# A change to a kernel

A Trainium2 kernel in raw Bass. Each change is traced through the code before it is run; then its result is given, and at the end why.

## The inputs

The reference program's inputs, by name, type and shape:

~~~text
x: float32 [1250, 512]
src: int32 [20000]
dst: int32 [20000]
edge_attr_8: float32 [20000, 8]
edge_type_2: int32 [20000]
edge_weight: float32 [20000]
L0_gnn_weight: float32 [512, 512]
L0_gnn_bias: float32 [512]
L1_gnn_basis1: float32 [30, 512, 512]
L1_gnn_att1: float32 [2, 30]
L1_gnn_gate_w1: float32 [2, 512, 1]
L1_gnn_root1: float32 [512, 512]
L1_gnn_bias1: float32 [512]
L1_gnn_basis2: float32 [30, 512, 512]
L1_gnn_att2: float32 [2, 30]
L1_gnn_gate_w2: float32 [2, 512, 1]
L1_gnn_root2: float32 [512, 512]
L1_gnn_bias2: float32 [512]
L2_gnn_W: float32 [512, 512]
L2_gnn_b: float32 [512]
L3_gnn_Wq: float32 [512, 512]
L3_gnn_bq: float32 [512]
L3_gnn_Wk: float32 [512, 512]
L3_gnn_bk: float32 [512]
L3_gnn_Wv: float32 [512, 512]
L3_gnn_bv: float32 [512]
L3_gnn_Wo: float32 [512, 512]
L3_gnn_bo: float32 [512]
~~~

## The kernel

This version passes the check below. Parts that the changes do not touch are left out, as marked.

~~~python
from contextlib import ExitStack
import concourse.bass as bass
from concourse import mybir
F32 = mybir.dt.float32
F16 = mybir.dt.float16
BF16 = mybir.dt.bfloat16
I32 = mybir.dt.int32
ALU = mybir.AluOpType
ACT = mybir.ActivationFunctionType
AX = mybir.AxisListType
P = 128
NODES = 1250
NT = -(-NODES // P)
NN = NT * P
D = 512
FT = D // P
EDGES = 20000
EC = 125
CH = EDGES // EC
HALF = CH // 2
HEADS = 8
DK = D // HEADS
BASES = 30
BJ = BASES * FT
RELS = 2
EPS = 1e-5
CW = 32
TT = NN // CW
MA = 4
MH = CW * MA
# ... lines 31 to 36 left out
RB = 256
# ... lines 38 to 49 left out
ZF = 40
ZS = 2
ZE = 14
ZB = 16
def gnn_resnorm(nc, a, out):
    ctx = ExitStack()
    with ctx:
        def sb(name, shape, dt):
            return ctx.enter_context(nc.sbuf_tensor(name, shape, dt))
        def sem(name):
            return ctx.enter_context(nc.semaphore(name))
        def dram(name, shape, dt):
            return nc.dram_tensor(name, shape, dt, kind="Internal").ap()
        bias_d = dram("bias_d", (DUMP + GC * P, HEADS), F32)
        w_d = [dram(f"w_d{i}", (RELS * FT, P, 2, D), F16) for i in range(2)]
        tab_d = dram("tab_d", (1, TT), I32)
        key_d = dram("key_d", (1, EDGES), F32)
        max_d = dram("max_d", (QUADS, NT * 4, P), F16)
        XX = sb("XX", [P, NT * D + FT * NN], F32)
        X = XX[:, 0:NT * D].rearrange("p (k f) -> p k f", k=NT)
        XT = XX[:, NT * D:].rearrange("p (f n) -> p f n", f=FT)
        R1 = sb("R1", [P, 2 * NT * NN], F16)
        R2 = sb("R2", [P, NT * NN], F32)
        R3 = sb("R3", [P, RELS * FT * NN], F32)
        W = sb("W", [P, 3, FT, D], F32)
        ident = sb("ident", [P, P], F32)
        ident16 = sb("ident16", [P, P], F16)
        ones = sb("ones", [P, P], F32)
        ones16 = sb("ones16", [P, P], F16)
        b16 = sb("b16", [P, 2, D], F16)
        attbd = sb("attbd", [P, 2, RELS, FT], F32)
        stat = sb("stat", [P, 16], F32)
        gw16 = sb("gw16", [P, 2, 2, FT, RELS], F16)
        gate = sb("gate", [P, NT, RELS], F32)
        qkb = sb("qkb", [DK, 2, HEADS], F32)
        w_b = W[:, :, :, :].rearrange("p a b c -> p (a b c)")
        r1 = R1[:, :]
        r1f = R1[:, :].bitcast(F32)
        r2 = R2[:, :]
# ... lines 89 to 95 stand in the diff
        assert HOTS * NN // 2 + 4 * NN <= RELS * FT * NN
        o = 0
        def in_w(n):
            nonlocal o
            o += n
            assert o <= 3 * FT * D
            return w_b[:, o - n:o]
        ah = [in_w(NN) for b in range(2)]
        al = [in_w(NN // 2).bitcast(F16) for b in range(2)]
        key = in_w(CH)
        base = in_w(TT).rearrange("p (t u) -> p t u", u=4)
        iota16 = in_w(NN // 2).bitcast(F16)
        tab = in_w(TT)[0:1, :].bitcast(I32)
        assert o >= 2 * FT * D
        zero = in_w(NN)
        more = zero.bitcast(F16).rearrange("p (s r) -> p s r", s=MORE)
        o = 0
        def tmp(n):
            nonlocal o
            o += n
            assert o <= NT * NN
            return r1f[:, o - n:o]
        src_i = tmp(CH).bitcast(I32)
        dst_i = tmp(CH).bitcast(I32)
        typ_i = tmp(CH).bitcast(I32)
        wgt = tmp(CH)
        dcm_i = tmp(2 * EC).bitcast(I32).rearrange("p (g e) -> p g e", g=2)
        dcm = tmp(2 * EC).rearrange("p (g e) -> p g e", g=2)
        ext = tmp(4)
        diag4 = tmp(4 * HALF).rearrange("p (q c) -> p q c", q=4)
        crow = tmp(4 * HALF)
        ramp = tmp(CH)
        inside = tmp(CH)
        cond = tmp(CH)
        val = tmp(CH)
        bound = tmp(2)
        lohi = tmp(2)
        tabi = tmp(3).bitcast(I32)
        upper = tmp(TT)
        attin = tmp(2 * RELS)
        jmask = tmp(FT)
        jp = tmp(2)
        jpi = tmp(2).bitcast(I32)
        visits = tmp(1)
        rowf = tmp(CH)
        parts_i = tmp(CH).bitcast(I32)
        parts = tmp(CH)
        part_col = tmp(CH)
        over = tmp(CH)
# ... lines 145 to 155 stand in the diff
        SUP = r3[:, 0:NT * D].bitcast(F16).rearrange("p (q k f) -> p q k f", q=2, k=NT)
        Z = r3.bitcast(F16).rearrange("p (r q k f) -> p r q k f", r=RELS, q=2, k=NT)
        basis = [region[:, at:at + 8 * D].rearrange("p (s t n) -> p s t n", s=2, t=4)
                 for region, at in ((r3, NT * D), (r2, 8 * D))]
        wst = [region[:, at:at + 4 * D].bitcast(F16).rearrange("p (g h q n) -> p g h q n", g=2, q=2, h=2)
               for region, at in ((w_b, 0), (r2, 16 * D))]
        def whole(at):
            return r2[:, at:at + FT * D].rearrange("p (f n) -> p f n", f=FT)
        SPLITS = [(whole(0), 2), (whole(2 * FT * D), 2), (whole(3 * FT * D), 0), (whole(4 * FT * D), 1),
                  (whole(0), 2), (whole(FT * D), 0)]
        o = 5 * FT * D
        HT = r2[:, o:o + D]
        o += D
        bhl = r2[:, o:o + BC * HEADS].bitcast(F16).rearrange("p (c m) -> p c m", c=BC)
        o += BC * HEADS
        bramp = r2[:, o:o + GC * EC // 2].bitcast(F16)
        BM = r2[:, 0:GC * BC * EC // 2].bitcast(F16).rearrange("p (c e) -> p c e", c=BC)
        BMW = r2[:, GC * BC * EC // 2:GC * BC * EC].bitcast(F16).rearrange("p (c e) -> p c e", c=BC)
        BK = r2[:, FT * D:FT * D + 2 * BC * EC].rearrange("p (s n) -> p s n", s=2)
        o = FT * D
        def tmp2(n):
            nonlocal o
            o += n
            assert o <= 2 * FT * D
            return r2[:, o - n:o]
        bsrc_c = tmp2(2 * EC).bitcast(I32).rearrange("p (g e) -> p g e", g=2)
        bdst_c = tmp2(2 * EC).bitcast(I32).rearrange("p (g e) -> p g e", g=2)
        bsrc_t = tmp2(CH).bitcast(I32)
        bdst_t = tmp2(CH).bitcast(I32)
        bsf = tmp2(2 * EC).rearrange("p (g e) -> p g e", g=2)
        bdf = tmp2(2 * EC).rearrange("p (g e) -> p g e", g=2)
        btf = tmp2(CH)
        o = 2 * HEADS * NN // 2 + NN // 2 + RB
        def kept(n):
            nonlocal o
            o += n
            assert o <= NT * NN
            return r2[:, o - n:o]
        attr = kept(CH * HEADS).rearrange("p (c h) -> p c h", h=HEADS)
# ... lines 195 to 212 left out
        def halves(region, slot, n):
            return region[0:n, slot * HEADS * NN // 2:(slot + 1) * HEADS * NN // 2].bitcast(F16).rearrange(
                "p (h n) -> p h n", h=HEADS)
        QHH = halves(r2, 0, P)
        QL = halves(r2, 1, DK + 1)
        KHL = halves(r3, 0, P)
# ... lines 219 to 224 left out
        mxT = r1f[:, o1 + 160:o1 + 160 + P].bitcast(F16).rearrange("p (q n) -> p q n", q=QUADS)
# ... lines 226 to 233 left out
        junk = r2[:, o2:o2 + NN // 2].bitcast(F16)
        negative = r2[0:DK, o2 + NN // 2 + P:o2 + NN // 2 + P + DK // 2].bitcast(F16)
# ... lines 236 to 242 left out
        PS = ctx.enter_context(nc.psum_tensor("PS", [P, 8, 512], F32))
# ... lines 244 to 256 left out
        own_made = sem("own_made")
# ... lines 258 to 260 left out
        built = sem("built")
        evicted = sem("evicted")
        stored = [sem(f"stored{j}") for j in range(4)]
        a_built = sem("a_built")
# ... lines 265 to 267 left out
        x_pad = sem("x_pad")
# ... lines 269 to 358 left out
        def tile_ranges(eng, t4):
            ap = tab[:, bass.ds(t4 * 4, 4)]
# ... lines 361 to 390 left out
        def TURNED(i):
            return PS[:, 2 * (i % 3):2 * (i % 3) + 2, :].rearrange("p a b -> p (a b)").bitcast(F16)
# ... lines 393 to 401 left out
        def _(sp):
# ... lines 403 to 405 left out
            sp.dma_start(typ_i, a["type_t"]).then_inc(edges_in, 16)
            sp.dma_start(wgt, a["weight_t"]).then_inc(edges_in, 16)
            for i in range(2):
                sp.dma_start(attin[0:BJ, RELS * i:RELS * (i + 1)], a[f"att{i + 1}_r"]).then_inc(edges_in, 16)
                sp.dma_start(gw[:, i, :, :], a[f"gate_w{i + 1}_t"].rearrange("p (t r) -> p t r", r=RELS)).then_inc(
                    edges_in, 16)
            sp.dma_start(qkb[:, 0, :], a["bq_t"]).then_inc(edges_in, 16)
            sp.dma_start(qkb[:, 1, :], a["bk_t"]).then_inc(edges_in, 16)
            sp.wait_ge(brow_zero, 1)
            for n, name in enumerate(BIASES):
                sp.dma_start(brow[32 * (n % 4):32 * (n % 4) + 2, n // 4, :],
                             a[name].rearrange("(u n) -> u n", u=1).broadcast_to([2, D])).then_inc(edges_in, 16)
            sp.wait_ge(tab_out, 1)
            sp.dma_start(tab_d[0, :].rearrange("(t k) -> t k", k=1), tabi[0:TT, 0:1]).then_inc(tab_out, 16)
            sp.wait_ge(tab_out, 17)
            sp.dma_start(tab, tab_d).then_inc(tab_in, 16)
            for t in range(TT):
                k, j = divmod(t, 4)
                if j == 0 and k >= 2:
                    sp.wait_ge(a0_made, k - 1)
                sp.wait_ge(evicted, t + 3)
                for r in range(RELS):
                    sp.dma_start(CT[32 * j:32 * j + 32, r, k, :], stage16[32 * r:32 * r + 32, j, 0:NN]).then_inc(
                        stored[j], 16)
                sp.dma_start(al[k % 2][32 * j:32 * j + 32, :], stage16[64:96, j, 0:NN]).then_inc(stored[j], 16)
                sp.dma_start(ah[k % 2][32 * j:32 * j + 32, :], stage[96:128, j, :]).then_inc(stored[j], 16)
            def load_basis(m):
                layer, s = divmod(m, MIXES)
                sp.dma_start(basis[layer][:, m % 2, :, :].rearrange("p c n -> p (c n)"),
                             a[f"basis{layer + 1}_s"][s]).then_inc(basis_in[m % 2], 16)
            def mixed(m):
                if m % MIXES < MIXES - 2:
                    sp.wait_ge(w_done, m + 1)
                    load_basis(m + 2)
            def weights_in(layer):
                for r in range(RELS):
                    for q in range(2):
                        sp.dma_start(W16[:, r, q, :, :],
                                     w_d[layer][FT * r:FT * (r + 1), :, q, :].rearrange("j p n -> p j n")).then_inc(
                                         w_in[layer], 16)
            def load_whole(n, name):
                sp.dma_start(SPLITS[n][0].rearrange("p t n -> p (t n)"), a[name]).then_inc(late_in[n], 16)
            sp.wait_ge(a_built, 1)
            for k in range(0, NT - 1, 3):
                sp.dma_start(X[:, k:k + 3, :], a["x"][k * P:(k + 3) * P, :].rearrange("(k p) f -> p k f", p=P)).then_inc(
                    x_in[k // 3], 16)
            sp.wait_ge(zero_out, 16 * ZS)
            sp.dma_start(W0.rearrange("p t n -> p (t n)"), a["W0"]).then_inc(w0_in, 16)
            sp.wait_ge(x_pad, 1)
            sp.dma_start(X[0:LAST, NT - 1, :], a["x"][(NT - 1) * P:NODES, :]).then_inc(x_in[3], 16)
            for j in range(4):
                sp.wait_ge(stored[j], 64 * (NT + 1))
            for m in range(2):
                load_basis(m)
            for m in range(MIXES):
                mixed(m)
            sp.wait_ge(a0_made, NT)
            sp.wait_ge(w_stored, 64 * MIXES // 2)
            weights_in(0)
            sp.wait_ge(o_done, NT)
            load_whole(0, "root1")
            sp.dma_start(bdst_c[0:HALF, :, :], a["dst_c"].rearrange("(g c) e -> c g e", g=2)).then_inc(b_in, 16)
            sp.dma_start(bsrc_c[0:HALF, :, :], a["src_c"].rearrange("(g c) e -> c g e", g=2)).then_inc(b_in, 16)
            sp.dma_start(bdst_t, a["dst_t"]).then_inc(b_in, 16)
            sp.dma_start(bsrc_t, a["src_t"]).then_inc(b_in, 16)
            sp.dma_start(attr, a["attr_t"]).then_inc(b_in, 16)
            for m in range(2):
                load_basis(MIXES + m)
            sp.wait_ge(keyc_made, 1)
            sp.dma_start(key_d[0, :].rearrange("(g c e) -> c g e", g=2, e=EC), bdf[0:HALF, :, :]).then_inc(key_out, 16)
            sp.wait_ge(key_out, 16)
            sp.wait_ge(bkey_made, 1)
            def load_keys(b):
                sp.dma_start(BK[:, b % 2, :],
                             key_d[:, b * BC * EC:(b + 1) * BC * EC].broadcast_to([P, BC * EC])).then_inc(
                                 k_in[b % 2], 16)
            for b in range(2):
                load_keys(b)
            for i in range(NT):
                sp.wait_ge(bm_made, i + 1)
                load_keys(i + 2)
                if i < 8:
                    for m in range(4):
                        mixed(MIXES + 4 * i + m)
            sp.wait_ge(w_stored, 64 * MIXES)
# ... lines 491 to 535 left out
                sp.wait_ge(x_made, 3 * NT + i + 1)
                sp.dma_start(out[i * P:i * P + n, :], X[0:n, i, :]).then_inc(out_sem, 16)
            sp.wait_ge(out_sem, 16 * NT)
        @block.gpsimd
        def _(pool):
            pool.memset(brow, 0.0).then_inc(brow_zero, 1)
            pool.iota(iota16, [[1, NN]], base=0, channel_multiplier=0,
                      allow_small_or_imprecise_dtypes=True).then_inc(const, 1)
            pool.iota(pidx[:, :], [[0, 1]], base=0, channel_multiplier=1,
                      allow_small_or_imprecise_dtypes=True).then_inc(const, 1)
            pool.iota(jpi[:, 0:1], [[0, 1]], base=0, channel_multiplier=1).then_inc(const, 1)
            pool.memset(ident[:, :], 0.0).then_inc(const, 1)
            pool.memset(ident16[:, :], 0.0).then_inc(const, 1)
            pool.memset(upper[:, :], 1.0).then_inc(const, 1)
            pool.memset(ones[:, :], 1.0).then_inc(const, 1)
            pool.memset(ones16[:, :], 1.0).then_inc(const, 1)
            pool.memset(eps, EPS).then_inc(const, 1)
            pool.wait_ge(const, 9)
            for m in (ident, ident16):
                pool.affine_select(out=m[:, :], in_=m[:, :], compare_op=ALU.not_equal, fill=1.0,
                                   base=0, pattern=[[-1, P]], channel_multiplier=1).then_inc(const, 1)
            pool.affine_select(out=upper, in_=upper, compare_op=ALU.is_ge, fill=0.0,
                               base=0, pattern=[[1, TT]], channel_multiplier=-1).then_inc(const, 1)
            pool.memset(zero, 0.0).then_inc(zero_made, 1)
            pool.wait_ge(zero_made, 1)
            def zeros(n):
                cells = bias_d[0:DUMP, :].rearrange("(n p s) h -> n p (s h)", n=ZF, p=P)
                if n < ZS:
                    pool.dma_start(cells[n].rearrange("p (a b) -> p a b", b=NN),
                                   zero.rearrange("p (u n) -> p u n", u=1).broadcast_to([P, 2, NN])).then_inc(
                                       zero_out, 16)
                else:
                    pool.dma_start(cells[n], cells[0]).then_inc(zero_out, 16)
            for n in range(ZS):
                zeros(n)
            pool.wait_ge(zero_out, 16 * ZS)
            for n in range(ZS, ZE):
                zeros(n)
            for k in range(NT):
                pool.wait_ge(built, 4 * k + 3)
                for n in range(ZE + ZB * k // NT, ZE + ZB * (k + 1) // NT):
                    zeros(n)
            pool.wait_ge(a_built, 1)
            pool.memset(X[:, NT - 1, :], 0.0).then_inc(x_pad, 1)
            pool.wait_ge(o_done, NT)
            pool.wait_ge(w_in[0], 16 * 4)
            for n in range(ZE + ZB, ZF):
                zeros(n)
            pool.iota(bramp, [[-1, GC * EC]], base=GC * EC, channel_multiplier=0,
                      allow_small_or_imprecise_dtypes=True).then_inc(bramp_made, 1)
            pool.wait_ge(zero_out, 16 * ZF)
            for b in range(BATCHES):
                if b == BATCHES - 1:
                    pool.wait_ge(loops_out, NT)
                    pool.memset(KH[DK:DK + 1, :, :], MSCALE).then_inc(kone_made, 1)
                pool.wait_ge(bsl_made, b + 1)
                for c in range(b * BC, (b + 1) * BC):
                    if c and c % GC == 0:
                        pool.wait_ge(scattered, 16 * c)
                    pool.indirect_dma_start(bias_d, bass.IndirectOffsetOnAxis(ap=idx[0:EC, c:c + 1], axis=0),
                                            attr[0:EC, c, :], None, bounds_check=DUMP + GC * P - 1, oob_is_err=True,
                                            compute_op=ALU.add).then_inc(scattered, 16)
        CONST = 12
        EDGE_LOADS = 11 + len(BIASES)
        @block.vector
        def _(dve):
            V = nc.vector
            chain = [0]
            def step(ins):
                chain[0] += 1
                ins.then_inc(vs, 1)
                dve.wait_ge(vs, chain[0])
            dve.sem_inc(more_made, CH)
            dve.wait_ge(const, CONST)
            dve.wait_ge(edges_in, 16 * EDGE_LOADS)
            step(V.tensor_copy(dcm[0:HALF, :, :], dcm_i[0:HALF, :, :]))
            V.tensor_reduce(ext[0:HALF, 0:2], dcm[0:HALF, :, :], AX.X, ALU.min)
            step(V.tensor_reduce(ext[0:HALF, 2:4], dcm[0:HALF, :, :], AX.X, ALU.max))
            for q in range(4):
                ins = V.tensor_scalar(diag4[0:HALF, q, :], ident[0:HALF, 0:HALF], ext[0:HALF, q:q + 1], None, ALU.mult)
            ins.then_inc(ready, 1)
            step(V.tensor_scalar(flat(base[0:EC, :, :]), iota16[0:EC, 0:TT], float(NN), None, ALU.mult))
            V.tensor_scalar(bound[0:TT, 0:1], pidx[0:TT, :], float(CW), None, ALU.mult)
            step(V.tensor_scalar(bound[0:TT, 1:2], pidx[0:TT, :], float(CW), float(CW - 1), ALU.mult, ALU.add))
            step(V.tensor_scalar(ramp[0:TT, :], iota16[0:TT, 0:CH], -1.0, float(CH), ALU.mult, ALU.add))
            dve.wait_ge(ext_t, 1)
            step(V.tensor_copy(crow[0:TT, :], mm_out(0, 4 * HALF, TT)))
            step(V.tensor_scalar(inside[0:TT, :], crow[0:TT, 0:CH], bound[0:TT, 1:2], None, ALU.is_le))
            step(V.scalar_tensor_tensor(cond[0:TT, :], crow[0:TT, CH:2 * CH], bound[0:TT, 0:1], inside[0:TT, :],
                                        ALU.is_ge, ALU.mult))
            step(V.tensor_tensor(val[0:TT, :], cond[0:TT, :], ramp[0:TT, :], ALU.mult))
            step(V.tensor_reduce(lohi[0:TT, 0:1], val[0:TT, :], AX.X, ALU.max))
            step(V.tensor_scalar(lohi[0:TT, 0:1], lohi[0:TT, 0:1], -1.0, float(CH), ALU.mult, ALU.add))
            step(V.tensor_scalar(lohi[0:TT, 0:1], lohi[0:TT, 0:1], float(CH - FIXED - 1), None, ALU.min))
            step(V.tensor_scalar(ramp[0:TT, :], iota16[0:TT, 0:CH], 1.0, None, ALU.add))
            step(V.tensor_tensor(val[0:TT, :], cond[0:TT, :], ramp[0:TT, :], ALU.mult))
            step(V.tensor_reduce(lohi[0:TT, 1:2], val[0:TT, :], AX.X, ALU.max))
            step(V.scalar_tensor_tensor(lohi[0:TT, 1:2], lohi[0:TT, 0:1], float(FIXED + 1), lohi[0:TT, 1:2], ALU.add, ALU.max))
            V.scalar_tensor_tensor(visits[0:TT, :], lohi[0:TT, 1:2], -float(FIXED), lohi[0:TT, 0:1], ALU.add,
                                   ALU.subtract).then_inc(ready, 1)
            step(V.tensor_copy(rowf[0:EC, :], src_i[0:EC, :]))
            dve.wait_ge(ext_t, 2)
            step(V.tensor_tensor(bound[0:TT, 0:1], PS[0:TT, 3, 0:1], lohi[0:TT, 1:2], ALU.subtract))
            step(V.tensor_scalar(bound[0:TT, 0:1], bound[0:TT, 0:1], float(CH), None, ALU.add))
            V.tensor_copy(tabi[0:TT, 0:1], bound[0:TT, 0:1])
            V.tensor_copy(tabi[0:TT, 1:2], lohi[0:TT, 0:1])
            step(V.tensor_copy(tabi[0:TT, 2:3], visits[0:TT, :]))
            for k in range(2):
                step(V.tensor_scalar(tabi[0:TT, 0:1], tabi[0:TT, 0:1], 8, None, ALU.logical_shift_left))
                step(V.tensor_tensor(tabi[0:TT, 0:1], tabi[0:TT, 0:1], tabi[0:TT, k + 1:k + 2], ALU.bitwise_or))
            V.tensor_copy(inside[0:TT, 0:1], visits[0:TT, :]).then_inc(tab_out, 1)
            step(V.tensor_copy(part_col[0:EC, :], dst_i[0:EC, :]))
            step(V.tensor_scalar(parts_i[0:EC, :], part_col[0:EC, :], 1.0 / CW, None, ALU.mult))
            step(V.tensor_copy(parts[0:EC, :], parts_i[0:EC, :]))
            step(V.scalar_tensor_tensor(part_col[0:EC, :], parts[0:EC, :], -float(CW), part_col[0:EC, :], ALU.mult,
                                        ALU.add))
            for test, by in ((ALU.is_lt, -1.0), (ALU.is_ge, 1.0)):
                edge = 0.0 if by < 0 else float(CW)
                step(V.tensor_scalar(over[0:EC, :], part_col[0:EC, :], edge, by, test, ALU.mult))
                step(V.tensor_tensor(parts[0:EC, :], parts[0:EC, :], over[0:EC, :], ALU.add))
# ... lines 656 to 675 stand in the diff
            step(V.tensor_copy(jp[:, 0:1], jpi[:, 1:2]))
            step(V.tensor_scalar(jmask, iota16[:, 0:FT], jp[:, 0:1], None, ALU.is_equal))
            for i in range(2 * RELS):
                V.tensor_scalar(attbd[0:BJ, i // RELS, i % RELS, :], jmask[0:BJ, :], attin[0:BJ, i:i + 1],
                                None, ALU.mult)
            step(V.tensor_reduce(lowrow, ident[:, :].rearrange("p (g u) -> p g u", u=32)[:, :, 1], AX.X, ALU.add))
            step(V.tensor_scalar(lowrow, lowrow, -1.0, None, ALU.mult))
            step(V.tensor_copy(b16[:, :, :], brow))
            V.scalar_tensor_tensor(b16[:, :, :], b16[:, :, :], lowrow, brow, ALU.mult, ALU.add).then_inc(b16_made, 1)
            dve.wait_ge(zero_out, 16 * ZS)
            dve.wait_ge(own_made, 1)
            dve.wait_ge(b16_made, 1)
            dve.wait_ge(tab_in, 16)
            def make(rng, t4, j):
                lo, hi, off = rng
                def fixed(m):
                    V.tensor_scalar(hot[0:EC, FIXED * (j % 2) + m, :], iota16[0:EC, :], base[0:EC, bass.ds(t4, 1), j],
                                    key[0:EC, bass.ds(lo + m, 1)], ALU.add, ALU.is_equal).then_inc(hot_made, 1)
                dve.wait_ge(built, t4 * 4 + (j + 1))
                fixed(0)
                with dve.Fori(lo + FIXED, hi) as c:
                    v = c + off
                    dve.wait_ge(more_used, v + 1)
                    V.tensor_scalar(flat(more[0:EC, bass.ds(v & (MORE - 1), 1), :]), iota16[0:EC, :],
                                    base[0:EC, bass.ds(t4, 1), j], key[0:EC, bass.ds(c, 1)], ALU.add,
                                    ALU.is_equal).then_inc(more_made, 1)
                for m in range(1, FIXED):
                    fixed(m)
            def asum(k, b):
                for j in range(4):
                    dve.wait_ge(stored[j], (k + 2) * 64)
                V.tensor_tensor(ah[b], ah[b], al[b], ALU.add).then_inc(asum_made, 1)
            def a0_low(k, b):
                dve.wait_ge(a0h_made, k + 1)
                V.tensor_tensor(flat(A16[:, 1, bass.ds(k, 1), :]), ah[b], flat(A16[:, 0, bass.ds(k, 1), :]),
                                ALU.subtract).then_inc(a0_made, 1)
            def windows(t4, lag, b):
                rngs = tile_ranges(dve, t4)
                make(rngs[0], t4, 0)
# ... lines 715 to 729 left out
            V.tensor_tensor(A16[:, 1, NT - 2, :], ah[0], A16[:, 0, NT - 2, :], ALU.subtract).then_inc(a0_made, 1)
# ... lines 731 to 734 left out
            V.tensor_tensor(A16[:, 1, NT - 1, :], ah[1], A16[:, 0, NT - 1, :], ALU.subtract).then_inc(a0_made, 1)
            def turned_low(n, i):
                dve.wait_ge(xth_made, (n - 1) * NT + i + 1)
                V.tensor_tensor(XT16[:, 1, :, i * P:(i + 1) * P],
                                PS[:, 6 + i % 2, :].rearrange("p (a b) -> p a b", a=FT),
                                XT16[:, 0, :, i * P:(i + 1) * P], ALU.subtract).then_inc(xt_made, 1)
            def mixed_low(m):
                layer, h = m // MIXES, m % 2
                dve.wait_ge(wh_made, m + 1)
                V.tensor_tensor(wst[layer][:, m // 2 % 2, h, 1, :], mm_out(MIXED(m), D), wst[layer][:, m // 2 % 2, h, 0, :],
                                ALU.subtract).then_inc(wl_made, 1)
            def split_low(n):
                src, slot = SPLITS[n]
                dve.wait_ge(w16h_made, n + 1)
                V.tensor_tensor(W16[:, slot, 1, :, :], src, W16[:, slot, 0, :, :], ALU.subtract).then_inc(w16_made, 1)
            def norm(s, i):
# ... lines 751 to 753 left out
                if s == 3:
                    V.scalar_tensor_tensor(x, z, dis[:, i:i + 1], x, ALU.mult, ALU.add).then_inc(o_used, 1)
# ... lines 756 to 762 left out
                V.tensor_scalar(x, x, mv[:, 0:1], rstd, ALU.subtract, ALU.mult).then_inc(x_made, 1)
                dve.wait_ge(x_made, NORMS[s] * NT + i + 1)
            def z_low(s, k):
                for r in range(ZRELS[s]):
# ... lines 767 to 769 left out
                    V.scalar_tensor_tensor(Z[:, r, 1, k, :], mm_out(zi % 2, D), scale, Z[:, r, 0, k, :], ALU.mult,
                                           ALU.subtract).then_inc(zl_made, 1)
            dve.wait_ge(evicted, TT + 2)
            V.memset(PS[:, 2, :], 0.0)
            V.memset(PS[:, 5, :], 0.0).then_inc(ps_zero, 1)
            for i in range(NT + 2):
                if i >= 2:
                    dve.wait_ge(suph_made, i - 1)
                    V.tensor_tensor(SUP[:, 1, i - 2, :], mm_out(i % 2, D), SUP[:, 0, i - 2, :],
                                    ALU.subtract).then_inc(sup_made, 1)
# ... lines 780 to 789 left out
            for k in range(1, NT):
                z_low(1, k)
                if k == 2:
# ... lines 793 to 795 left out
                    V.scalar_tensor_tensor(bdf[0:HALF, :, :], bdf[0:HALF, :, :], float(NN), bsf[0:HALF, :, :],
                                           ALU.mult, ALU.add).then_inc(keyc_made, 1)
                    V.tensor_copy(bkey[0:EC, :], bdst_t[0:EC, :])
                    step(V.tensor_copy(btf[0:EC, :], bsrc_t[0:EC, :]))
                    V.scalar_tensor_tensor(bkey[0:EC, :], bkey[0:EC, :], float(NN), btf[0:EC, :],
                                           ALU.mult, ALU.add).then_inc(bkey_made, 1)
                if k == 3:
                    V.tensor_reduce(bmax[0:EC, :], attr[0:EC, :, :].rearrange("p c h -> p h c"), AX.X,
                                    ALU.max).then_inc(bmax_made, 1)
                    for e in range(GC):
                        V.tensor_scalar(own_ramp[:, e:e + 1], pidx, -1.0, float((GC - e) * EC), ALU.mult, ALU.add)
                    for e in range(GC):
                        V.tensor_scalar(own_dump[:, e:e + 1], pidx, float(DUMP + e * P), None, ALU.add)
                if k == 5:
# ... lines 810 to 812 left out
                    V.tensor_scalar(diag8[0:HEADS, :], ident[0:HEADS, 0:HEADS], bmax1[0:HEADS, :], None,
                                    ALU.mult).then_inc(bdiag_made, 1)
                if k == 7:
                    dve.wait_ge(bmb_done, 1)
                    V.tensor_tensor(attr[0:EC, :, :], attr[0:EC, :, :],
                                    PS[0:EC, 6, 0:HEADS].rearrange("p (u h) -> p u h", u=1).broadcast_to(
                                        [EC, CH, HEADS]), ALU.subtract).then_inc(bdiff_made, 1)
            def matched(b, lows=()):
# ... lines 821 to 829 left out
                V.tensor_tensor(BM[0:EC, :, :].rearrange("p (g i) e -> p g i e", i=GC),
                                BK[0:EC, b % 2, :].rearrange("p (g u e) -> p g u e", u=1, e=GC * EC).broadcast_to(four),
                                bkey[0:EC, cs].rearrange("p (g i u) -> p g i u", i=GC, u=1).broadcast_to(four),
                                ALU.is_equal).then_inc(bm_made, 1)
                dve.wait_ge(bm_made, b + 1)
                low()
                step(V.tensor_tensor(BMW[0:EC, :, :], BM[0:EC, :, :],
                                     bramp[0:EC, :].rearrange("p (u e) -> p u e", u=1).broadcast_to(
                                         [EC, BC, GC * EC]), ALU.mult))
# ... lines 839 to 841 left out
                step(V.tensor_scalar(bhl[0:EC, :, 0:HEADS], attr[0:EC, cs, :], BSCALE, None, ALU.mult))
                V.scalar_tensor_tensor(bhl[0:EC, :, HEADS:], attr[0:EC, cs, :], BSCALE, bhl[0:EC, :, 0:HEADS],
                                       ALU.mult, ALU.subtract).then_inc(bhl_made, 1)
                V.tensor_tensor(notrep[0:EC, :].rearrange("p (g i) -> p g i", i=GC),
                                first[0:EC, :].rearrange("p (g i) -> p g i", i=GC),
                                own_ramp[0:EC, :].rearrange("p (u i) -> p u i", u=1).broadcast_to([EC, BC // GC, GC]),
                                ALU.not_equal)
                step(V.tensor_tensor(moved[0:EC, :].rearrange("p (g i) -> p g i", i=GC),
                                     own_dump[0:EC, :].rearrange("p (u i) -> p u i", u=1).broadcast_to(
                                         [EC, BC // GC, GC]),
                                     bkey[0:EC, cs].rearrange("p (g i) -> p g i", i=GC), ALU.subtract))
                step(V.tensor_tensor(moved[0:EC, :], moved[0:EC, :], notrep[0:EC, :], ALU.mult))
# ... lines 854 to 901 left out
            V.tensor_scalar(negative, ident16[0:DK, 0:DK], -1.0, None, ALU.mult).then_inc(negative_made, 1)
            for i in range(NT):
                norm(3, i)
                blk = CT[:, 0, i, i * P:(i + 1) * P]
                V.tensor_tensor(blk, blk, ident16[:, :], ALU.subtract).then_inc(loops_out, 1)
# ... lines 907 to 912 left out
            def neighbours(i):
                dve.wait_ge(mt_done, i + 1)
                V.tensor_scalar(nmask[:, i, 0:NODES], TURNED(i)[:, 0:NODES], 0.0, -BIG, ALU.is_equal, ALU.mult).then_inc(
# ... lines 916 to 925 left out
            def max_kept(q):
                mxf = mx[:, q, :, :].rearrange("p a b -> p (a b)")
                V.scalar_tensor_tensor(mxk[:, q, :], mxf, -BIG / 10, mxf, ALU.is_gt, ALU.mult).then_inc(mxk_made, 1)
            def max_turned(q):
                dve.wait_ge(mxt_done, q + 1)
                V.tensor_scalar(mxT[0:NT * 4, q, :], mm_out(BANK_OF("m", q), P, NT * 4), -1.0 / MSCALE, None, ALU.mult).then_inc(
# ... lines 932 to 944 left out
            def weigh(n):
# ... lines 946 to 950 left out
                V.scalar_tensor_tensor(p, p, BIG,
                                       BR[t % NB].rearrange("p (r h) -> p h r", h=HEADS)[:, 4 * q:4 * q + 4, 0:w],
                                       ALU.min, ALU.mult).then_inc(p_made, 1)
# ... lines 954 to 964 left out
            def divided(rb, q):
# ... lines 966 to 970 left out
                V.tensor_tensor(y, y, rden[:, q, 0:w].rearrange("p (u r) -> p u r", u=1).broadcast_to([P, 2, w]),
                                ALU.mult).then_inc(y_made, 1)
# ... lines 973 to 978 left out
            def normalised(k, lo, hi):
                dve.wait_ge(std4_made, k + 1)
                step(V.reciprocal(rstds[:, lo:hi], rstds[:, lo:hi]))
                for i in range(lo, hi):
                    V.tensor_scalar(X[:, i, :], X[:, i, :], mvs[:, i, 0:1], rstds[:, i:i + 1], ALU.subtract,
                                    ALU.mult).then_inc(x_made, 1)
# ... lines 985 to 1006 left out
        def _(act):
            S = nc.scalar
# ... lines 1009 to 1012 left out
            def a0_high(k, b):
                act.wait_ge(asum_made, k + 1)
                S.activation(flat(A16[:, 0, bass.ds(k, 1), :]), ah[b], ACT.Copy).then_inc(a0h_made, 1)
            def group(t4, b=None):
                for j in range(4):
                    act.wait_ge(built, t4 * 4 + (j + 3))
# ... lines 1019 to 1164 left out
            def high_part(g):
# ... lines 1166 to 1168 left out
                for e in range(2):
                    h = 2 * o_ + e
                    ins = S.activation((QHH, KHL)[which][0:DK, h, lo:hi],
                                       PS[DK * e:DK * (e + 1), BANK_OF("q", g), 0:hi - lo],
                                       ACT.Identity, bias=qkb[:, which, h:h + 1])
                ins.then_inc(qkh_made, 1)
            def low_part(g):
# ... lines 1176 to 1178 left out
                for e in range(2):
                    h = 2 * o_ + e
                    low = KHL[DK:P, h, lo:hi] if which else QL[0:DK, h, lo:hi]
                    ins = S.activation(low, PS[DK * e:DK * (e + 1), BANK_OF("q", g), 0:hi - lo], ACT.Identity,
                                       bias=qkb[:, which, h:h + 1])
                ins.then_inc(qkl_made, 1)
# ... lines 1185 to 1206 left out
            act.wait_ge(s_used, NT * HEADS)
            def y_kept(rb, q):
                n = rb * QUADS + q
                act.wait_ge(pv_done, QUADS * NT * rb + QUADS * (NT - 1) + q + 1)
                w = width(rb)
                S.activation(yT[:, 2 * q:2 * q + 2, rb * RB:rb * RB + w],
                             PS[:, 4 + q, :].rearrange("p (e r) -> p e r", e=2)[:, :, 0:w], ACT.Copy).then_inc(y_read, 1)
            for n in range(STEPS):
                rb, m = divmod(n, QUADS * NT)
                act.wait_ge(st_done, n + 1)
                if n >= 4:
                    act.wait_ge(pv_done, n - 3)
                w = width(rb)
                S.activation(ER[:, n % 4, :].rearrange("p (h r) -> p h r", h=4)[:, :, 0:w],
                             PS[:, 2 * (n % 2):2 * (n % 2) + 2, :].rearrange("p a (e r) -> p (a e) r", e=2)[:, :, 0:w],
                             ACT.Exp, scale=DK ** -0.5).then_inc(e_made, 1)
                if rb and m in (0, 1):
                    y_kept(rb - 1, m)
            for q in range(QUADS):
                y_kept(NRB - 1, q)
            def deviations(k, lo, hi):
                act.wait_ge(stats_made, hi)
                S.activation(rstds[:, lo:hi], mvs[:, lo:hi, 1], ACT.Sqrt, bias=eps).then_inc(std4_made, 1)
            deviations(0, 0, 2 * (NRB - 1))
            deviations(1, 2 * (NRB - 1), NT)
        @block.tensor
        def _(pe):
            T = nc.tensor
            pe.wait_ge(const, CONST)
            pe.wait_ge(ready, 1)
            T.matmul(mm_out(0, 4 * HALF, TT), ones[0:HALF, 0:TT], diag4[0:HALF, :, :].rearrange("p a b -> p (a b)"),
                     start=True, stop=True).then_inc(ext_t, 1)
            pe.wait_ge(ready, 2)
            T.matmul(mm_out(3, 1, TT), upper[0:TT, :], visits[0:TT, :], start=True, stop=True).then_inc(ext_t, 1)
            pe.sem_inc(more_used, CH + MORE)
            pe.sem_inc(built, 2)
            pe.wait_ge(tab_in, 16)
            def build(rng, j, t4):
                lo, hi, off = rng
# ... lines 1246 to 1252 stand in the diff
                    pe.wait_ge(hot_made, t4 * 16 + (FIXED * j + m + 1))
                    return visit(lo + m, lambda p0, p1: hot[0:EC, FIXED * (j % 2) + m, p0:p1], m == 0)
                pe.wait_ge(evicted, t4 * 4 + (j + 1))
                fixed(0)
                with pe.Fori(lo + FIXED, hi) as c:
                    v = c + off
                    pe.wait_ge(more_made, v + 1)
                    visit(c, lambda p0, p1: flat(more[0:EC, bass.ds(v & (MORE - 1), 1), p0:p1]),
                          False).then_inc(more_used, 1)
                for m in range(1, FIXED):
                    ins = fixed(m)
                ins.then_inc(built, 1)
            pe.wait_ge(own_made, 1)
            with pe.Fori(0, NT) as t4:
                rngs = tile_ranges(pe, t4)
                for j in range(4):
                    build(rngs[j], j, t4)
            pe.sem_inc(a_built, 1)
            def mix(m):
                layer = m // MIXES
                pe.wait_ge(basis_in[m % 2], 16 * (m // 2 + 1))
                if m >= 2:
                    pe.wait_ge(wl_made, m - 1)
                for c in range(4):
                    ins = T.matmul(PS[32 * c:32 * c + RELS * FT, MIXED(m), :],
                                   attbd[0:BJ, layer, :, :].rearrange("p r j -> p (r j)"),
                                   basis[layer][0:BJ, m % 2, c, :], start=True, stop=True, skip_group_check=True)
                ins.then_inc(w_done, 1)
            def turn(n, i):
                if n == 0:
                    pe.wait_ge(x_in[i // 3], 16)
                elif n == 2:
                    pe.wait_ge(h_made, i + 1)
                else:
                    pe.wait_ge(x_made, {1: 0, 3: 1, 4: 2}[n] * NT + i + 1)
                if n * NT + i >= 2:
                    pe.wait_ge(xt_made, n * NT + i - 1)
                for f in range(FT):
                    src = HT[:, f * P:(f + 1) * P] if n == 2 else X[:, i, f * P:(f + 1) * P]
                    ins = T.transpose(PS[:, 6 + i % 2, f * P:(f + 1) * P], src, ident[:, :])
                ins.then_inc(xt_done, 1)
            def gates(layer, i):
# ... lines 1295 to 1299 left out
                for n, (p, q) in enumerate(THREE):
                    for f in range(FT):
                        ins = T.matmul(PS[:, 3, RELS * i:RELS * (i + 1)], XT16[:, p, f, i * P:(i + 1) * P],
                                       gw16[:, q, layer, f, :], start=n == 0 and f == 0, stop=n == 2 and f == FT - 1)
                ins.then_inc(gate_done, 1)
            def z_tile(s, k):
                pe.wait_ge(xt_made, s * NT + k + 1)
                for r in range(ZRELS[s]):
# ... lines 1308 to 1315 left out
                    for n, (lhs, rhs) in enumerate(terms):
                        ins = T.matmul(mm_out(zi % 2, D), lhs, rhs, start=n == 0, stop=n == len(terms) - 1)
                    ins.then_inc(zz_done, 1)
            def out_tile(s, i, mixes=()):
# ... lines 1320 to 1338 left out
                for n, (lhs, rhs) in enumerate(terms):
                    ins = T.matmul(mm_out(4 + i % 2, D), lhs, rhs, start=n == 0, stop=n == len(terms) - 1)
                    if mixes and n % every == every - 1 and n < len(terms) - 1:
                        mix(mixes.pop(0))
                ins.then_inc(o_done, 1)
            pe.wait_ge(evicted, TT + 2)
            pe.wait_ge(ps_zero, 1)
            pe.wait_ge(b16_made, 1)
            for i in range(NT + 2):
                if i < NT:
                    turn(0, i)
                if i >= 2:
# ... lines 1351 to 1356 left out
                    for f in range(FT):
                        ins = T.matmul(mm_out(i % 2, D), XT[:, f, rows], W0[:, f, :], start=f == 0, stop=f == FT - 1)
                    ins.then_inc(sup_done, 1)
# ... lines 1360 to 1387 left out
            def summed(b):
# ... lines 1389 to 1391 left out
                for c in range(BC):
                    for i in range(GC):
                        ins = T.matmul(PS[0:EC, 0, 16 * c:16 * c + 16],
                                       BM[0:EC, c // GC * GC + i, c % GC * EC:(c % GC + 1) * EC],
                                       bhl[0:EC, c // GC * GC + i, :], start=i == 0, stop=i == GC - 1)
                ins.then_inc(bsum_done, 1)
# ... lines 1398 to 1417 left out
            def degrees(i):
                pe.wait_ge(csum_made, i + 1)
                for k in range(NT):
                    ins = T.matmul(PS[:, 3, 32 + i:33 + i], CT[:, 0, k, i * P:(i + 1) * P], ones16[:, 0:1],
                                   start=k == 0, stop=k == NT - 1)
                ins.then_inc(deg_done, 1)
# ... lines 1424 to 1463 left out
            def queries_keys(g):
# ... lines 1465 to 1467 left out
                for n, (p, q) in enumerate(THREE):
                    for f in range(FT):
                        ins = T.matmul(mm_out(BANK_OF("q", g), hi - lo), W16[:, 1 + which, q, f, o_ * P:(o_ + 1) * P],
                                       XT16[:, p, f, lo:hi], start=n == 0 and f == 0, stop=n == 2 and f == FT - 1)
                ins.then_inc(q_done, 1)
            def less_high(g):
# ... lines 1474 to 1476 left out
                for e in range(2):
                    ins = T.matmul(PS[DK * e:DK * (e + 1), BANK_OF("q", g), 0:hi - lo], negative,
                                   (QHH, KHL)[which][0:DK, 2 * o_ + e, lo:hi], start=False, stop=True,
                                   skip_group_check=True)
                ins.then_inc(ql_done, 1)
# ... lines 1482 to 1490 left out
            def neighbours(i):
                if i >= 3:
                    pe.wait_ge(nmask_made, i - 2)
                for k in range(NT):
                    ins = T.transpose(TURNED(i)[:, k * P:(k + 1) * P], CT[:, 0, k, i * P:(i + 1) * P], ident16[:, :])
                ins.then_inc(mt_done, 1)
            def max_scores(idx):
# ... lines 1498 to 1500 left out
                for b, (lo, hi) in enumerate(REAL):
                    ins = T.matmul(mm_out(3 * (idx % 2) + b, hi - lo), QHH[:, h, i * P:(i + 1) * P],
                                   KHL[:, h, lo:hi], start=True, stop=True)
                ins.then_inc(s_done, 1)
# ... lines 1505 to 1547 left out
            def scores(n):
# ... lines 1549 to 1556 left out
                for i in range(4):
                    h = 4 * q + i
                    for k, (key, query) in enumerate(((KHL, QHH), (KH, QL))):
                        ins = T.matmul(PS[:, 2 * (n % 2) + i // 2, (i % 2) * RB:(i % 2) * RB + w],
                                       key[:, h, j * P:(j + 1) * P], query[:, h, cols], start=k == 0, stop=k == 1)
                ins.then_inc(st_done, 1)
            def weighted(n):
# ... lines 1564 to 1576 left out
                for i in range(4):
                    ins = T.matmul(PS[32 * i:32 * i + 32, 6, q * RB:q * RB + w], ones[:, 0:32],
                                   ER[:, n % 4, i * RB:i * RB + w],
                                   start=j == 0 and q == 0, stop=j == NT - 1, skip_group_check=True)
                ins.then_inc(pv_done, 1)
# ... lines 1582 to 1648 left out
~~~

## The check

Each version is built for the chip and then run in the instruction-level simulator with its race detector on. The run must end, and the outputs must be finite and agree with the reference within bounds. A version can fail by a data race, a semaphore race, a deadlock, NaN or inf, wrong values, a read of memory that it has not written, or a refusal by the build. The simulator fills memory that was never written with NaN and refuses most reads of bytes that still belong to an earlier tile. The race detector takes semaphore waits and drains, with what follows from them, as order. Queue order serves between TensorE's matmuls and transposes, except in the row-tile case below; on another engine it does not order a compute instruction's write after an earlier compute instruction's read, whatever the distance. It also counts as data races, when nothing orders them, two engines on one PSUM bank and 32-partition quadrant, reads included; two matmuls from different row tiles of one tiling mode into one bank and quadrant; and two Pool instructions in which different Q7 cores both read or both write the same 16 partitions, the cores being counted from each operand's start partition. A wait on an engine's compute instruction covers its earlier compute instructions. Most reads of SBUF or PSUM bytes last written under another tensor's name are refused, padding included.

## Change 1, to the kernel above

~~~diff
--- before.py
+++ after.py
@@ -89,7 +89,7 @@
         r3 = R3[:, :]
         CT = R1[:, :].rearrange("p (r k n) -> p r k n", r=2, k=NT)
         A16 = r2.bitcast(F16).rearrange("p (q k n) -> p q k n", q=2, k=NT)
-        own = XX[:, :].bitcast(F16).rearrange("p (c m w) -> p c m w", c=CH, m=MA)
+        own = XX[:, :].bitcast(F16).rearrange("p (m w c) -> p m w c", c=CH, m=MA)
         hot = r3[:, 0:HOTS * NN // 2].bitcast(F16).rearrange("p (s r) -> p s r", s=HOTS)
         stage = r3[:, HOTS * NN // 2:HOTS * NN // 2 + 4 * NN].rearrange("p (s r) -> p s r", s=4)
         stage16 = stage.bitcast(F16)
@@ -145,11 +145,12 @@
         gw = tmp(2 * FT * RELS).rearrange("p (i f r) -> p i f r", i=2, f=FT)
         lowrow = tmp(1)
         o = 0
-        eq = r2[:, o:o + CH * CW // 2].bitcast(F16).rearrange("p (c w) -> p c w", c=CH)
+        eq = r2[:, o:o + CH * CW // 2].bitcast(F16).rearrange("p (w c) -> p w c", c=CH)
         o += CH * CW // 2
-        valA = r2[:, o:o + CH * MA // 2].bitcast(F16).rearrange("p (c m) -> p c m", m=MA)
+        valA = r2[:, o:o + CH * MA // 2].bitcast(F16).rearrange("p (m c) -> p m c", m=MA)
         o += CH * MA // 2
         brow = r2[:, o:o + 2 * D].rearrange("p (a n) -> p a n", a=2)
+        part16 = r2[:, o + 2 * D:o + 2 * D + CH // 2].bitcast(F16)
         XT16 = XX[:, NT * D:].bitcast(F16).rearrange("p (q f n) -> p q f n", q=2, f=FT)
         W16 = w_b.bitcast(F16).rearrange("p (s q f n) -> p s q f n", s=3, q=2, f=FT)
         W0 = W[:, 2, :, :]
@@ -656,20 +657,19 @@
                 step(V.scalar_tensor_tensor(part_col[0:EC, :], over[0:EC, :], -float(CW), part_col[0:EC, :], ALU.mult,
                                             ALU.add))
             step(V.scalar_tensor_tensor(key[0:EC, :], parts[0:EC, :], float(NN), rowf[0:EC, :], ALU.mult, ALU.add))
-            V.tensor_scalar(valA[0:EC, :, 0], typ_i[0:EC, :], 0, None, ALU.is_equal)
-            V.tensor_scalar(valA[0:EC, :, 1], typ_i[0:EC, :], 0, None, ALU.not_equal)
-            step(V.tensor_copy(valA[0:EC, :, 3], wgt[0:EC, :]))
-            step(V.tensor_tensor(valA[0:EC, :, 2], wgt[0:EC, :], valA[0:EC, :, 3], ALU.subtract))
-            step(V.tensor_tensor(eq[0:EC, :, :],
-                                 part_col[0:EC, :].rearrange("p (c u) -> p c u", u=1).broadcast_to([EC, CH, CW]),
-                                 iota16[0:EC, 0:CW].rearrange("p (u w) -> p u w", u=1).broadcast_to([EC, CH, CW]),
-                                 ALU.is_equal))
+            V.tensor_scalar(valA[0:EC, 0, :], typ_i[0:EC, :], 0, None, ALU.is_equal)
+            V.tensor_scalar(valA[0:EC, 1, :], typ_i[0:EC, :], 0, None, ALU.not_equal)
+            step(V.tensor_copy(valA[0:EC, 3, :], wgt[0:EC, :]))
+            step(V.tensor_tensor(valA[0:EC, 2, :], wgt[0:EC, :], valA[0:EC, 3, :], ALU.subtract))
+            step(V.tensor_copy(part16[0:EC, :], part_col[0:EC, :]))
+            for w in range(CW):
+                ins = V.tensor_scalar(eq[0:EC, w, :], part16[0:EC, :], float(w), None, ALU.is_equal)
+            step(ins)
             V.tensor_copy(rowf[0:EC, 0:1], rowf[0:EC, 0:1]).then_inc(ready, 1)
-            V.tensor_tensor(own[0:EC, 0:CH, :, :],
-                            eq[0:EC, 0:CH, :].rearrange("p c (u w) -> p c u w", u=1).broadcast_to(
-                                [EC, CH, MA, CW]),
-                            valA[0:EC, 0:CH, :].rearrange("p c (m u) -> p c m u", u=1).broadcast_to(
-                                [EC, CH, MA, CW]), ALU.mult).then_inc(own_made, 1)
+            V.tensor_tensor(own[0:EC, :, :, :],
+                            eq[0:EC, :, :].rearrange("p (u w) c -> p u w c", u=1).broadcast_to([EC, MA, CW, CH]),
+                            valA[0:EC, :, :].rearrange("p m (u c) -> p m u c", u=1).broadcast_to([EC, MA, CW, CH]),
+                            ALU.mult).then_inc(own_made, 1)
             step(V.tensor_copy(gw16[:, 0, :, :, :], gw))
             V.tensor_tensor(gw16[:, 1, :, :, :], gw, gw16[:, 0, :, :, :], ALU.subtract)
             step(V.tensor_scalar(jpi[:, 1:2], jpi[:, 0:1], FT - 1, None, ALU.bitwise_and))
@@ -1246,7 +1246,7 @@
                 def visit(c, hots, first):
                     for b, (p0, p1) in enumerate(PIECES):
                         ins = T.matmul(mm_out(3 * (j % 2) + b, p1 - p0),
-                                       own[0:EC, bass.ds(c, 1), :, :].rearrange("p c m w -> p (c m w)"),
+                                       own[0:EC, :, :, bass.ds(c, 1)].rearrange("p m w c -> p (m w c)"),
                                        hots(p0, p1), start=first, stop=True, skip_group_check=True)
                     return ins
                 def fixed(m):
~~~

### Trace

1. The diff, hunk by hunk.
- `own` over `XX` goes from (c m w) to (m w c).
- `eq` over `R2` goes from (c w) to (w c), `valA` from (c m) to (m c). New `part16` lies behind `brow` in `R2`.
- The DVE writes of `valA` follow the new order. A copy fills `part16`, 32 `tensor_scalar` compares replace one `tensor_tensor` for `eq`, and the product into `own` has axes m, w, c.
- The stationary operand in `visit` is now `own[0:EC, :, :, bass.ds(c, 1)]`. No semaphore, PSUM bank or count is edited.

2. Sizes. `CH` = 20000/125 = 160, `NT` = 10, `NN` = 1280. `own` holds 4·32·160 = 20480 fp16, and `XX` holds 10·512 + 4·1280 = 10240 fp32 = 20480 fp16, an exact fit. `eq` takes words 0..2560 of `r2`, `valA` 2560..2880, `brow` 2880..3904, `part16` 3904..3984. `R2` has 12800 words, so there is room.

3. Does another writer touch words 3904..3984 early? `pool.memset(brow, 0.0)` and the bias DMAs end at 3904. `A16` covers them: its q=0, k=6 block is words 3840..4480. `a0_high` writes it after `asum_made`, which follows `stored`, then `evicted`, then `built`, then the PE wait on `own_made`. The `part16` reads precede the `own` product on DVE, behind `step(ins)`. Ordered. The first write of `part16` is its `step(V.tensor_copy(...))`, over rows 0:125 and all 160 columns, before the first read.

4. The 32 compares: w=0 writes fp16 0..160 of `eq`, w=15 writes 2400..2560, w=31 writes 4960..5120. Outputs are disjoint and the input is only read. `step(ins)` adds one increment and waits for that count on w=31; a wait on an instruction covers its earlier ones. `part_col` is 0..31, exact in fp16, so the compare with `float(w)` gives the same 0 or 1 as before. `step` counts in `chain`, so fewer or more steps shift no constant.

5. `valA`: planes 0 and 1 are unsynchronised writes, plane 3 is stepped, and plane 2 reads plane 3 after that wait. All are covered before the product. Conversion to fp16 happens on the same values, so the high and low weight parts agree with the earlier version.

6. The product: output [125, 4, 32, 160]. `eq` has steps 0, 160, 1; `valA` has 160, 0, 1. Each needs at most three free dimensions, within the three-dimensional patterns that the Trainium skill's page on DVE scalar operands gives for this form. Both inputs start at partition 0 in SBUF. Element (m, w, c) is eq[w,c]·valA[m,c], the old value at a new place.

7. The matmul. For c=0 the columns are fp16 offsets 0, 160, ..., 20320; for c=80 they begin at 80; for c=159 they end at 20479. Column m·32+w keeps its meaning, so PSUM quadrants 0..3 still hold planes 0..3 for the stage copies. m and w merge (5120 = 32·160), and c has size 1. The step of 160 is legal and inside the fast-load range in the Trainium skill's page on TensorE. Whether the builder folds the trailing size-one axis with step 1 is not printed; the resulting pattern itself is one legal step and count.

8. The footprint changes, though. Formerly chunk c used words 64c..64c+64 of `XX`; now every visit crosses all of `XX`, X included. Can the x loads overtake the last visits? SP waits `evicted` up to 39+3 = 42 before `a_built`. The PE waits `evicted` ≥ t+1 for tile t with two bank sets, so 42 means all 40 tiles evicted, each eviction behind `built`, which hangs on the tile's last matmul. Closed for SP by `sp.wait_ge(evicted, t + 3)`.

9. The other writer of X is `pool.memset(X[:, NT - 1, :], 0.0)`, words 4608..5120. Earlier these belonged to chunks 72..79; now they hold mw columns 57 to 63 of every chunk, which tile 39 still reads. Pool's last `built` wait is 4·9+3 = 39. With 2 from `pe.sem_inc(built, 2)` this covers only 37 tiles, so tiles 37, 38 and 39 rest on `pool.wait_ge(a_built, 1)`.

10. `a_built` comes from `pe.sem_inc(a_built, 1)` after the PE loop, not from a matmul. The Trainium skill's page on PSUM warns that a trailing sequencer increment follows dispatch only, so on silicon it is no completion signal. The check states that a wait on an engine's compute instruction covers its earlier compute instructions; if the standalone increment counts as such, tile 39's reads are ordered before the memset. The printed lines do not show how `sem_inc` is lowered, nor whether leaving `Fori` drains. This stays a real but undecided risk. In the earlier version the last tiles' chunks, clamped near the end of 160, lay far from these words, so that pass does not settle it.

11. Later writers: the evictions into `XT` and DVE's writes of `X` and `XT` come behind PE's own transposes, which follow `pe.wait_ge(evicted, TT + 2)`, which is 42. `SUP` and the basis buffers do not touch `XX`. Closed.

12. Weighing. Values, shapes, space and first writes hold. The riskiest new access is tile 39's read of `own` against Pool's memset of X's last tile, held by `pool.wait_ge(a_built, 1)` behind `pe.sem_inc(a_built, 1)`; if the increment falls under the check's rule that a wait on a compute instruction covers earlier compute instructions, this should close. If it does not, a data race is the failure. The forecast leans to a pass, with that reservation.

Verdict before the run: it passes the check (chance of passing: 62 in 100).

### Result

The version failed with a data race.

~~~text
RaceCondition: Single-core race (core 0)
WRITE(XX) without proper synchronization with prior op READ(XX) which is PE instruction #602, but this WRITE is only synchronized with PE instructions through #584.
Prior Instruction I-6505 :  PE Matmult out=[dt.float32@PS_set+2560:[[4096, 128], [1, 256]]] in=[dt.float16@R3_set+6144:[[20480, 125], [1, 256]], dt.float16@XX_set:R[PE_tmp_6501][[20480, 125], [160, 128]]] start_tensor_calc=True stop_tensor_calc=True tile_size=(128, 128) tile_position=(0, 0) 
Current Instruction I-692 :  PL Memset wait:S[a_built]>=1 out=[dt.float32@XX_set+4608:[[10240, 128], [1, 512]]] mode=Const constant=0  update:S[x_pad]++1
~~~

## Trying a fix

Steps 9 and 10 found this fault. The Memset at XX+4608, 512 words, waits only for a_built, whose `pe.sem_inc` covers no unfinished matmul; PE #602 lies past #584. A matmul's own increment can order it, and tile 39's brings built to 42. SP's loads already follow evicted 42.

~~~diff
--- before.py
+++ after.py
@@ -577,5 +577,5 @@
                 for n in range(ZE + ZB * k // NT, ZE + ZB * (k + 1) // NT):
                     zeros(n)
-            pool.wait_ge(a_built, 1)
+            pool.wait_ge(built, TT + 2)
             pool.memset(X[:, NT - 1, :], 0.0).then_inc(x_pad, 1)
             pool.wait_ge(o_done, NT)
~~~

`built` starts with 2 and gains one from the last matmul of each of 40 tiles, so `TT + 2` counts every increment and covers all earlier reads of `own`. No increment is left uncounted, and PE never waits for `x_pad` inside the loop, so no deadlock appears. SP still uses `a_built`. The remaining risk is a later fault in the new layout that this race hid; the values and the other writers of `XX` look sound. Chance of passing: 88 in 100.

The patched version passed the check.

The run confirms that Pool's wait for `built` at 42 closes the race and exposes no second fault under the check; the patched version was not run on a chip. The patch cures the fault: all 40 tile matmul increments are now counted before the memset. It gives up no part of the change, and the only overlap lost is the unsafe one. A Pool wait for `evicted` at `TT + 2` could serve as well, untried.

## Why change 1 failed

The Trainium skill's page on PSUM gives the rule: a semaphore op runs on the sequencer, which waits for earlier instructions to be dispatched, not completed. An increment attached to the matmul fires on completion. Before the change the cleared words held only chunks 72 to 79, likely not visited by the last tiles. A chip can be harmed: late matmuls may read zeros (not run).

The trace in hindsight. Step 10 had the right pair and rule, then left it undecided: "if the standalone increment counts as such, tile 39's reads are ordered". It assumed that the clause about a wait on an engine's compute instruction might extend to a sequencer increment. The page it cited denies that, and the code pointed the same way: `built` rides on a matmul, while `a_built` is bare. Step 10 rightly left open whether leaving `Fori` drains; the report, which orders the memset only behind PE #584, credits no such drain. Step 12 then ranked this as closing.

Step 9 rightly left tiles 37, 38 and 39 to `a_built`; steps 10 and 12 then narrowed this to tile 39's reads. Step 9 is slightly off on one point: column 57 lies in the cleared words only for chunks 96 to 159, since 57·160 = 9120; columns 58 to 63 lie there for every chunk. Step 10 also says that the clamp put the last tiles' chunks near 160; `float(CH - FIXED - 1)` with `ALU.min` only caps the start. Step 8's closure for SP holds, and the patched version leaves SP's `a_built` wait as it was and passes.

To carry over. When a layout change spreads each read over a whole buffer, recheck every later writer of that buffer. A wait on a bare `sem_inc` after TensorE work that TensorE has neither drained nor waited for proves only that work's dispatch, so look for an increment attached to the last matmul, or for a drain before the `sem_inc`.
